# A change to a kernel

A Trainium2 kernel in Tile for eight cores. Each change is traced through the code before it is run; then its result is given, and at the end why.

## The inputs

From the reference program:

~~~python
kernel_name = 'mk_macaron_d2_jaxref_r8_5faf2a'
~~~

The reference program's inputs, by name, type and shape, before any split over the cores:

~~~text
L0_attn_x: bfloat16 [4, 512, 128]
L0_attn_W_DQ: bfloat16 [128, 32]
L0_attn_W_UQ: bfloat16 [32, 128]
L0_attn_W_QR: bfloat16 [32, 64]
L0_attn_W_DKV: bfloat16 [128, 32]
L0_attn_W_UK: bfloat16 [32, 128]
L0_attn_W_UV: bfloat16 [32, 128]
L0_attn_W_KR: bfloat16 [128, 4]
L0_attn_W_O: bfloat16 [128, 128]
L0_ffn_router_w: bfloat16 [128, 8]
L0_ffn_expert_bias: bfloat16 [8]
L0_ffn_w1: bfloat16 [8, 128, 128]
L0_ffn_w2: bfloat16 [8, 128, 128]
L0_ffn_w3: bfloat16 [8, 128, 128]
L0_ffn_sw1: bfloat16 [128, 128]
L0_ffn_sw2: bfloat16 [128, 128]
L0_ffn_sw3: bfloat16 [128, 128]
L1_attn_gate_W: bfloat16 [1152, 128]
L1_attn_value_W: bfloat16 [128, 128]
L1_attn_gamma: bfloat16 [128]
L1_attn_beta: bfloat16 [128]
L1_ffn_W_in: bfloat16 [2040, 128]
L1_ffn_b_in: bfloat16 [2040]
L1_ffn_W_out: bfloat16 [128, 2040]
~~~

## The kernel

This version passes the check below. Parts that the changes do not touch are left out, as marked.

~~~python
import numpy as np
import ml_dtypes
import concourse.bass as bass
from concourse import mybir
F32 = mybir.dt.float32
BF16 = mybir.dt.bfloat16
I32 = mybir.dt.int32
ALU = mybir.AluOpType
ACTF = mybir.ActivationFunctionType
AX = mybir.AxisListType
GROUPS = [list(range(8))]
SHIFTS = (0, -32, -16, -4, -1, 1, 4, 16, 32)
BIG = float(2 ** 20)
SCALE = float(1.0 / np.sqrt(np.float32(12.0)))
HALO = 32
LIM = 76.0 ** 2
def input_shard_spec():
    return {"L0_attn_x": (("core_a", "core_b"), None, None)}
def _tables():
    inv = 10000.0 ** (-np.arange(0, 4, 2, dtype=np.float64) / 4)
    pos = np.arange(512, dtype=np.float64)
    ang = pos[:, None] * inv
    cos, sin = np.cos(ang), np.sin(ang)
    tq = np.ones((32, 512))
    tk = np.ones((32, 512))
    for i in range(2):
        c, s = cos[:, i], sin[:, i]
        for t, (a, b) in enumerate(
            zip([c, c, s, s, s, s, c, c], [c, -s, -c, s, s, c, s, c])
        ):
            tq[8 + 8 * i + t] = a
            tk[8 + 8 * i + t] = b
    blk = lambda t, k: t[:, 128 * k:128 * (k + 1)]
    rope = []
    for order in ((3, 0, 2, 1), (2, 1, 0, 0)):
        q = np.concatenate([blk(tq, k) for k in order[:2]], 1)
        k_ = np.concatenate([blk(tk, k) for k in order], 1)
        rope.append(np.tile(np.concatenate([q, k_], 1), (4, 1)))
    rope = np.stack(rope)
    eye = np.eye(128)
    k_le_q = np.triu(np.ones((128, 128)))
    pa = np.zeros((128, 128))
    pb = np.zeros((128, 128))
    def anc(n):
        out = []
        while n > 0:
            p = (n - 1) // 2
            out.append((p, (n - 1) % 2))
            n = p
        return out
    for n in range(255):
        dst, col = (pa, n) if n < 127 else (pb, n - 127)
        ones = 0
        for a, bit in anc(n):
            dst[a, col] += BIG if bit else -BIG
            ones += bit
        dst[127, col] = -BIG * ones
    pa[:, 127] = 0
    pa[127, 127] = -BIG
    bo = np.zeros((128, 4))
    for r in range(4):
        bo[32 * r:32 * r + 8, r] = 1.0
        bo[32 * r + 8:32 * r + 24, r] = 0.5
    const = np.concatenate([eye, 0.5 * eye, k_le_q, pa, pb, bo, np.ones((128, 124))], 1)
    sel = np.stack([np.tile([1.0, 0.0], (128, 1)), np.tile([0.0, 1.0], (128, 1))])
    keep = np.tril(np.ones((128, 128)))
    one, nil = np.ones((128, 128)), np.zeros((128, 128))
    masks = []
    for lay in (((keep, one, one, one), (nil, keep, nil, nil)), ((keep, one, nil, one), (nil, keep, one, nil))):
        masks.append(np.concatenate([np.concatenate(r, 1) for r in lay], 1))
    amask = (np.stack(masks) - 1.0) * 1e30
    perm = np.zeros((2, 128, 2, 2, 128))
    for h in range(2):
        for t in range(2):
            for tok in range(128):
                b = h if t == 0 else 1 - h
                perm[h, tok, t, b if tok < 64 else 1 - b, tok] = 1.0
    return const, rope, sel, amask, perm.reshape(256, 512)
def kernel(tc, ins, outs):
    nc = tc.nc
    out = outs[0]
    const_np, rope_np, sel_np, amask_np, perm_np = _tables()
    bf = ml_dtypes.bfloat16
    const_d = nc.inline_tensor(const_np.astype(bf), name="kconst")
    rope_d = nc.inline_tensor(rope_np.astype(bf), name="krope")
    sel_d = nc.inline_tensor(sel_np.astype(np.float32), name="ksel")
    perm_d = nc.inline_tensor(perm_np.astype(bf), name="kperm")
    amask_d = nc.inline_tensor(amask_np.astype(bf), name="kamask")
    pid = nc.partition_id()
    hid = pid % 2
    V, A, G, PE = nc.vector, nc.scalar, nc.gpsimd, nc.tensor
    def nosync(later, earlier):
        tc.add_manual_dep(
            later.ins, earlier.ins.name,
            mybir.DependencyInfo(mybir.DependencyClass.NoSync, mybir.DependencyReason.DATA),
            reason="psum group order",
        )
    with (
        tc.sbuf_pool(name="w", bufs=1) as wp,
        tc.sbuf_pool(name="s", bufs=2) as sp,
        tc.psum_pool(name="acc", bufs=1) as ap,
        tc.psum_pool(name="bk", bufs=6) as bp,
    ):
        def wt(shape, dt, name):
            return wp.tile(shape, dt, name=name)
        def bank(shape, dt, name):
            return bp.tile(shape, dt, name=name, tag="bk")
        def st(shape, dt, name, bufs=4):
            return sp.tile(shape, dt, name=name, tag=name.split("@")[0], bufs=bufs)
        wz = wt([128, 512], BF16, "wz")
        V.memset(wz[:], 0.0)
        neghalf = wt([128, 1], F32, "neghalf")
        V.memset(neghalf[:], -0.5)
        A.preload_act_table_set("silu_and_others")
        xall = wt([128, 4, 128], BF16, "xall")
        xv = ins["L0_attn_x"][:, :, :].rearrange("b (k p) d -> p (b k) d", p=128)
        const = wt([128, 768], BF16, "const")
        nc.sync.dma_start(out=xall[:, 2:4, :], in_=xv[:, 2:4, :])
        nc.sync.dma_start(out=xall[:, 0:2, :], in_=xv[:, 0:2, :])
        nc.sync.dma_start(out=const[:, 0:128], in_=const_d[:, 0:128])
        ident = const[:, 0:128]
        halfI = const[:, 128:256]
        tri = const[:, 256:384]
        pathA = const[:, 384:512]
        pathB = const[:, 512:640]
        bo = const[:, 640:644]
        onec = const[:, 644:645]
        rw = wt([128, 8], BF16, "rw")
        eb = wt([128, 8], BF16, "eb")
        w1 = wt([128, 9, 128], BF16, "w1")
        w3 = wt([128, 9, 128], BF16, "w3")
        w2 = wt([128, 9, 128], BF16, "w2")
        def wload(t, n, e0):
            nc.sync.dma_start(out=t[:, e0:e0 + 4, :], in_=ins["L0_ffn_w" + n][e0:e0 + 4, :, :].rearrange("e d h -> d e h"))
        wload(w1, "1", 0)
        wload(w3, "3", 0)
        nc.sync.dma_start(out=rw[:], in_=ins["L0_ffn_router_w"][:, :])
        nc.sync.dma_start(out=eb[:], in_=ins["L0_ffn_expert_bias"][:].partition_broadcast(128))
        wload(w1, "1", 4)
        wload(w3, "3", 4)
        wdq = wt([128, 32], BF16, "wdq")
        wdkv = wt([128, 32], BF16, "wdkv")
        wkr = wt([128, 4], BF16, "wkr")
        wuq = wt([32, 128], BF16, "wuq")
        wqr = wt([32, 64], BF16, "wqr")
        wuk = wt([32, 128], BF16, "wuk")
        wuv = wt([32, 128], BF16, "wuv")
        wo = wt([128, 128], BF16, "wo")
        nc.sync.dma_start(out=w1[:, 8, :], in_=ins["L0_ffn_sw1"][:, :])
        nc.sync.dma_start(out=w3[:, 8, :], in_=ins["L0_ffn_sw3"][:, :])
        wload(w2, "2", 0)
        wload(w2, "2", 4)
        nc.sync.dma_start(out=w2[:, 8, :], in_=ins["L0_ffn_sw2"][:, :])
        small = []
        for t, n in ((wuq, "W_UQ"), (wqr, "W_QR"), (wkr, "W_KR"), (wdq, "W_DQ"), (wdkv, "W_DKV"), (wuk, "W_UK"), (wuv, "W_UV")):
            small.append(nc.gpsimd.dma_start(out=t[:], in_=ins["L0_attn_" + n][:, :]))
        rope = wt([128, 768], BF16, "rope")
        sel = wt([128, 2], F32, "sel")
        win = wt([128, 2, 8, 128], BF16, "win")
        V.memset(win[96:128, 0], 0.0)
        win_d = ins["L1_ffn_W_in"][:, :]
        wout = wt([128, 2040], BF16, "wout")
        brow = wt([16, 128], BF16, "brow")
        bin_d = ins["L1_ffn_b_in"][:]
        for c, off in ((0, 0), (1, 127)):
            rows = 127 + c
            src = win_d[off:off + rows, :]
            src = bass.AP(tensor=src.tensor, offset=src.offset, ap=[[128, rows], [255 * 128, 8], [1, 128]])
            nc.sync.dma_start(out=win[0:rows, c], in_=src)
            src = bin_d[off:off + 128]
            src = bass.AP(tensor=src.tensor, offset=src.offset, ap=[[255, 8], [1, 128]])
            nc.sync.dma_start(out=brow[8 * c:8 * c + 8, :], in_=src)
            if c == 0:
                nc.sync.dma_start(out=rope[:], in_=rope_d[:, :, :].rearrange("h p c -> (h p) c")[bass.ds(hid * 128, 128), :])
                nc.sync.dma_start(out=wout[:], in_=ins["L1_ffn_W_out"][:, :])
                nc.sync.dma_start(out=const[:, 128:768], in_=const_d[:, 128:768])
        perm = wt([128, 2, 256], BF16, "perm")
        nc.sync.dma_start(out=perm[:], in_=perm_d[bass.ds(hid * 128, 128), :].rearrange("p (t c) -> p t c", t=2))
        nc.sync.dma_start(out=wo[:], in_=ins["L0_attn_W_O"][:, :])
        nc.sync.dma_start(out=sel[:], in_=sel_d[:, :, :].rearrange("h p c -> (h p) c")[bass.ds(hid * 128, 128), :])
        gw = wt([128, 9, 128], BF16, "gw")
        vw = wt([128, 128], BF16, "vw")
        gam = wt([128, 128], BF16, "gam")
        bet = wt([128, 128], BF16, "bet")
        def late_loads():
            V.memset(gw[:, 0, 0:1], 0.0)
            g_ = nc.sync.dma_start(out=gw[:], in_=ins["L1_attn_gate_W"][:, :].rearrange("(n e) d -> e n d", n=9))
            for t, src in ((vw, ins["L1_attn_value_W"][:, :]), (gam, ins["L1_attn_gamma"][:].partition_broadcast(128)),
                           (bet, ins["L1_attn_beta"][:].partition_broadcast(128))):
                nosync(nc.sync.dma_start(out=t[:], in_=src), g_)
        rwh = wt([128, 8], BF16, "rwh")
        A.mul(rwh[:], rw[:], 0.5)
        hF = [wt([128, 128], BF16, "hF%d" % i) for i in range(4)]
        for i in range(4):
            V.memset(hF[i][96:128, :], 1.0)
        wuqp = wt([32, 16, 32], BF16, "wuqp")
        V.memset(wuqp[:], 0.0)
        wk = wt([128, 16, 32], BF16, "wk")
        V.memset(wk[:], 0.0)
        zrow = wt([1, 288], BF16, "zrow")
        V.memset(zrow[:], 0.0)
        vext = wt([128, 4, 16, 9], BF16, "vext")
        V.memset(vext[:, :, :, 8:9], 1.0)
        n_warm = [0]
        def warm(n, after=None):
            ps = bank([128, 512], F32, "warm%d" % n_warm[0])
            n_warm[0] += 1
            for _ in range(n):
                m = PE.matmul(ps[:], lhsT=wz[:, 0:128], rhs=wz[:], start=True, stop=True)
                if after is not None:
                    nosync(m, after)
        warm(8)
        last = {}
        def ln_stats(x, name, s6=None):
            mv = st([128, 2], F32, "mv@" + name)
            rs = st([128, 1], F32, "rs@" + name)
            if s6 is None:
                s6 = st([128, 6], F32, "s6@" + name)
                V.bn_stats(s6[:], x)
            V.bn_aggr(mv[:], s6[:])
            V.tensor_scalar(rs[:], mv[:, 1:2], 1e-5, None, op0=ALU.add)
            last["pow"] = G.tensor_tensor(rs[:], rs[:], neghalf[:], op=ALU.pow)
            return mv, rs
        def dum(n, cols=256):
            ps = bank([128, 512], F32, "dum%d" % n_warm[0])
            n_warm[0] += 1
            for _ in range(n):
                PE.matmul(ps[:, 0:cols], lhsT=wz[:, 0:128], rhs=wz[:, 0:cols], start=True, stop=True)
        def ln_x(x, mv, name):
            xm = st([128, 128], BF16, "xm@" + name)
            V.tensor_scalar(xm[:], x, mv[:, 0:1], None, op0=ALU.subtract)
            return xm
        def ln_h(x, name, stats=None, xm=None):
            mv, rs = stats or ln_stats(x, name)
            xm = xm or ln_x(x, mv, name)
            dg = st([128, 128], BF16, "dg@" + name)
            V.tensor_scalar(dg[:], ident, rs[:], None, op0=ALU.mult)
            return xm, dg
        def ln_t(xd, name, dst=None, rows=128, dve=False):
            ps = bank([128, 128], F32, "hTp@" + name)
            PE.matmul(ps[0:rows, :], lhsT=xd[0][:, 0:rows], rhs=xd[1][:], start=True, stop=True)
            if dst is None:
                dst = st([128, 128], BF16, "hT@" + name)[:]
            last[name] = (V.tensor_copy if dve else A.copy)(dst[0:rows], ps[0:rows, :])
            return dst
        def ln_T(x, name, dst=None, prio=0, rows=128):
            with tc.high_priority(offset=prio):
                return ln_t(ln_h(x, name), name, dst, rows)
        def gating(lgp, name, filler):
            mx = st([128, 2], F32, "mx@" + name)
# ... lines 251 to 273 left out
            for t in range(2):
                V.scalar_tensor_tensor(wg[:, t, :], tb[:, t, :], top[:, t, 1:2], sc[:, t, :], op0=ALU.is_ge, op1=ALU.mult)
            return [wg[:, t, :] for t in range(2)]
        PEM = {mybir.EngineType.PE}
        PVM = {mybir.EngineType.PE, mybir.EngineType.DVE}
        PVA = {mybir.EngineType.PE, mybir.EngineType.DVE, mybir.EngineType.Activation}
        def acc(t, name):
            return ap.tile([128, 512], F32, name=name, tag="acc%d" % t)
        def keep(a, n, cols=256):
            for _ in range(n):
                PE.matmul(a[:, 512 - cols:512], lhsT=wz[:, 0:128], rhs=wz[:, 0:cols], start=False, stop=False, skip_group_check=True)
        def moe_pair(xs, hT2, name, xos, ln, order, k, kg, kl):
            hts = [hT2[:, 128 * t:128 * t + 128] for t in range(2)]
            sts = [ln_stats(xs[t], "%s%d" % (ln, t)) for t in range(2)]
            xd = []
# ... lines 289 to 296 left out
            for t in range(2):
                if t == 0:
                    dum(kl, 512)
                ln_t(xd[t], "%s%d" % (ln, t), hts[t])
                dum(2, 128)
            PE.matmul(lgp[:, 0, :], lhsT=hts[0], rhs=rwh[:], start=True, stop=True)
            y = [acc(t, "%s_y%d" % (name, t)) for t in range(2)]
            gg, sab = {}, {}
            def AB(t, e0, mid=None):
                nm = "%s%d%d" % (name, t, e0)
                aps = bank([128, 4, 128], F32, nm + "a")
                bps = bank([128, 4, 128], F32, nm + "b")
                for j in range(4):
                    PE.matmul(aps[:, j, :], lhsT=w1[:, e0 + j, :], rhs=hts[t], start=True, stop=True)
                if mid is not None:
                    mid()
                for j in range(4):
                    PE.matmul(bps[:, j, :], lhsT=w3[:, e0 + j, :], rhs=hts[t], start=True, stop=True)
                sa = st([128, 4, 128], BF16, "sa4@" + nm, 4)
                A.activation(sa[:], aps[:], ACTF.Silu)
                sab[t, e0] = sa, bps
            def GG(t, e0):
                sa, bps = sab[t, e0]
                g = st([128, 4, 128], BF16, "gg4@%s%d%d" % (name, t, e0), 4)
                V.tensor_tensor(g[:], sa[:], bps[:], op=ALU.mult)
                gg[t, e0] = g
            def E8():
                ab = bank([128, 2, 256], F32, name + "ab8")
                PE.matmul(ab[:, 0, :], lhsT=w1[:, 8, :], rhs=hT2[:, :], start=True, stop=True)
                PE.matmul(ab[:, 1, :], lhsT=w3[:, 8, :], rhs=hT2[:, :], start=True, stop=True)
                sa = st([128, 256], BF16, "sa8@" + name, 2)
                A.activation(sa[:], ab[:, 0, :], ACTF.Silu)
                g = st([128, 256], BF16, "gg8@" + name, 2)
                V.tensor_tensor(g[:], sa[:], ab[:, 1, :], op=ALU.mult)
                return g
            def RW(t, e0, E=V):
                nm = "%s%d%d" % (name, t, e0)
                rp = bank([128, 4, 128], F32, nm + "r")
                for j in range(4):
                    PE.matmul(rp[:, j, :], lhsT=wgs[t][:, e0 + j:e0 + j + 1].to_broadcast([128, 128]), rhs=ident, start=True, stop=True)
                R = st([128, 4, 128], BF16, "R@" + nm, 4)
                A.copy(R[:], rp[:])
                g = gg[t, e0]
                return E.tensor_tensor(g[:], g[:], R[:], op=ALU.mult)
            def Y(t, e0):
                for j in range(4):
                    last["y"] = PE.matmul(y[t][:, 0:128], lhsT=gg[t, e0][:, j, :], rhs=w2[:, e0 + j, :], start=False, stop=(e0 == 4 and j == 3), skip_group_check=True)
            AB(0, 0, lambda: PE.matmul(lgp[:, 1, :], lhsT=hts[1], rhs=rwh[:], start=True, stop=True))
            wgs.extend(gating(lgp, name, lambda: None))
            AB(*order[0])
# ... lines 347 to 359 left out
            for t in range(2):
                PE.matmul(y[t][:, 0:128], lhsT=g8[:, 128 * t:128 * t + 128], rhs=w2[:, 8, :], start=True, stop=False, skip_group_check=True)
            Y(0, 0)
            Y(0, 4)
# ... lines 364 to 367 left out
        def flat(a):
            return a.rearrange("p a d -> p (a d)")
        x0 = [flat(xall[:, bass.ds(3 - hid, 1), :]), flat(xall[:, bass.ds(hid, 1), :])]
        x1 = [wt([128, 128], F32, "x1_%d" % t) for t in range(2)]
# ... lines 372 to 393 left out
        wq = wt([128, 512], BF16, "wq")
        A.copy(wq[:], wq_ps[:])
        A.copy(wk[:, :, 0:8], wk_ps[:].rearrange("p (h c) -> p h c", h=16))
        wv_ps = bank([128, 128], F32, "wv_ps")
        PE.matmul(wv_ps[:], lhsT=wdT[:, 1, :], rhs=wuv[:], start=True, stop=True)
        wv = wt([128, 128], BF16, "wv")
        A.copy(wv[:], wv_ps[:])
        wk_f = wk[:].rearrange("p h c -> p (h c)")
        hT = wt([128, 256], BF16, "hTa")
        winT = wt([128, 2, 8, 128], BF16, "winT")
        woutT = wt([128, 2, 8, 128], BF16, "woutT")
        win2 = wt([128, 2, 8, 128], BF16, "win2")
        def wtr(kind, c, q, act=False, after=None):
            ps = bank([128, 4, 128], BF16, "wtr%s%d%d" % (kind, c, q))
            for p in range(4):
                o = 255 * (4 * q + p) + 127 * c
                m = PE.transpose(ps[:, p, :], win2[:, c, 4 * q + p, :] if kind == "i" else wout[:, o:o + 128], ident)
                if after is not None:
                    nosync(m, after)
            last["wtr"] = (A.copy if act else V.tensor_copy)((winT if kind == "i" else woutT)[:, c, 4 * q:4 * q + 4], ps[:])
        def w2sub(c):
            for q in range(4):
                G.tensor_tensor(win2[:, c, 2 * q:2 * q + 2, 0:127], win[:, c, 2 * q:2 * q + 2, 0:127],
                                win[:, c, 2 * q:2 * q + 2, 127:128].to_broadcast([128, 2, 127]), op=ALU.subtract)
        QT = wt([128, 4, 256], BF16, "QT")
        QD = wt([128, 4, 128], BF16, "QD")
        KT = wt([128, 4, 256], BF16, "KT")
        KP = wt([128, 4, 256], BF16, "KP")
        hP = wt([128, 256], BF16, "hP")
        def proj(dst, col, w, src, tab, name):
            ps = bank([128, 4, 128], F32, name)
            for g in range(4):
                PE.matmul(ps[:, g, :], lhsT=w[:, 128 * g:128 * g + 128], rhs=src, start=True, stop=True)
            return V.tensor_tensor(dst[:, :, col:col + 128], ps[:], tab.unsqueeze(1).to_broadcast([128, 4, 128]), op=ALU.mult)
        def vproj(src, kb0, name):
            ps = bank([128, 2, 128], F32, name)
            for j in range(2):
                PE.matmul(ps[:, j, :], lhsT=src[:, 128 * j:128 * j + 128], rhs=wv[:], start=True, stop=True)
            V.tensor_copy(vext[:, kb0:kb0 + 2, :, 0:8], ps[:].rearrange("p j (h d) -> p j h d", h=16))
        o0t = acc(0, "oacc0")
        o0 = o0t[:, 0:144].rearrange("p (h c) -> p h c", h=16)
        o1 = ap.tile([128, 2, 16, 9], F32, name="oacc1", tag="acc1")
        def S(K, kc, Q, qc, half, name):
# ... lines 437 to 445 left out
            for i in range(2):
# ... lines 447 to 451 left out
                pts.append(pt)
            return pts
        def PV(pts, half, o, kb):
            for i in range(2):
                for g in range(4):
                    h = 4 * g + 2 * half + i
                    PE.matmul(o[:, h, :], lhsT=pts[i][:, g, :], rhs=vext[:, kb, h, :], start=False, stop=False, skip_group_check=True)
        x1m = wt([128, 2, 128], F32, "x1m")
        sq = wt([128, 4, 768], BF16, "sq")
# ... lines 461 to 464 left out
        with tc.manual_schedule(engines={mybir.EngineType.PE, mybir.EngineType.DVE, mybir.EngineType.Pool}):
            def kp(t):
                proj(KT, 128 * t, wk_f, hT[:, 128 * t:128 * t + 128], rope[:, 256 + 128 * t:384 + 128 * t], "kp%d" % t)
            def qp(t):
                proj(QT, 128 * t, wq, hT[:, 128 * t:128 * t + 128], rope[:, 128 * t:128 * t + 128], "qp%d" % t)
            st0 = ln_stats(x1[0][:], "ln20")
            st1 = ln_stats(x1[1][:], "ln21")
            xd0 = ln_x(x1[0][:], st0[0], "ln20")
            xd1 = ln_x(x1[1][:], st1[0], "ln21")
            PE.matmul(o0t[:, 0:144], lhsT=zrow[:, 0:128], rhs=zrow[:, 0:144], start=True, stop=False, skip_group_check=True)
            PE.matmul(o1[:].rearrange("p a h c -> p (a h c)"), lhsT=zrow[:, 0:128], rhs=zrow[:], start=True, stop=False, skip_group_check=True)
            keep(o0t, 6)
            xd0 = ln_h(x1[0][:], "ln20", st0, xd0)
# ... lines 478 to 490 left out
            nosync(pl, last["ln21"])
            sh = (pid // 2) * 2 + 1 - hid
            ev = [e[:, bass.ds(sh, 1), :].rearrange("p a f -> p (a f)") for e in evs]
            es = wt([128, 2, 128], BF16, "es")
            kp(1)
            late_loads()
            keep(o0t, 3)
            def mask(E, pts):
                for pt in pts:
                    E.tensor_tensor(pt[:], pt[:], tri.unsqueeze(1).to_broadcast([128, 4, 128]), op=ALU.mult)
            def sqr(E, n, X, c):
                E.tensor_tensor(sq[:, :, n:n + 128], X[:, :, c:c + 128], X[:, :, c:c + 128], op=ALU.mult)
# ... lines 503 to 525 left out
            ss0 = S(KT, 128, QT, 128, 0, "ass")
            proj(KP, 0, wk_f, hP[:, 0:128], rope[:, 512:640], "kpp0")
            PV(ll0, 0, o0, 0)
            mask(V, ll1)
            keep(o0t, 1)
            ss1 = S(KT, 128, QT, 128, 1, "ass")
            proj(KP, 128, wk_f, es[:, 1, :], rope[:, 640:768], "kpp1")
            PV(ls0, 0, o0, 1)
            V.tensor_tensor(sq[:, :, 512:768], KP[:], KP[:], op=ALU.mult)
# ... lines 535 to 565 left out
            for t in (1, 0):
                V.tensor_scalar(osb[t][:], o1[:, 1], sel[:, t:t + 1], None, op0=ALU.mult)
            on = wt([128, 2, 128], BF16, "on")
            tot = [st([128, 16, 9], F32, "tot@%d" % t, 2) for t in range(2)]
            rc = [st([128, 16, 1], F32, "rc@%d" % t) for t in range(2)]
            def fin(t, k):
                ot = o0 if t == 0 else o1[:, 0]
                if k == 0:
                    V.tensor_tensor(tot[t][:], osb[t][:], ot, op=ALU.add)
                elif k == 1:
                    V.reciprocal(rc[t][:], tot[t][:, :, 8:9])
                else:
                    V.tensor_tensor(on[:, t, :].rearrange("p (h d) -> p h d", h=16), tot[t][:, :, 0:8],
                                    rc[t][:].to_broadcast([128, 16, 8]), op=ALU.mult)
# ... lines 580 to 583 left out
            PE.transpose(bps_[:], brow[:], ident[0:16, 0:16])
            A.copy(win2[:, :, :, 127], bps_[:].rearrange("p (c k) -> p c k", c=2))
            wtr("o", 0, 0, True)
            PV(lp1, 1, o0, 3)
# ... lines 588 to 591 left out
        flag = nc.values_load(cnt[0:1, 0:1], min_val=0, max_val=16)
        with tc.If(flag < 16, preferred_fallthrough_block=False):
            am = wt([128, 2, 512], BF16, "am")
            nc.sync.dma_start(out=am[:], in_=amask_d[:, :, :].rearrange("h p c -> (h p) c")[bass.ds(hid * 128, 128), :].rearrange("p (t c) -> p t c", t=2))
            QTf = QT[:].rearrange("p g c -> p (g c)")
            KTf = KT[:].rearrange("p g c -> p (g c)")
            KPf = KP[:].rearrange("p g c -> p (g c)")
            vf = vext[:].rearrange("p k h c -> p k (h c)")
            with tc.For_i(0, 4, 1) as gi:
# ... lines 601 to 608 left out
                for t in range(2):
                    for r in range(4):
                        nmn = "%d_%d" % (t, r)
                        ps = bank([128, 512], F32, "fs" + nmn)
                        PE.matmul(ps[:], lhsT=Qc[32 * r:32 * r + 32, 128 * t:128 * t + 128], rhs=Kc[32 * r:32 * r + 32, :], start=True, stop=True)
                        scr = st([128, 512], F32, "fsc@" + nmn, 2)
                        V.tensor_scalar(scr[:], ps[:], -80.0, 80.0, op0=ALU.max, op1=ALU.min)
                        V.tensor_tensor(scr[:], scr[:], am[:, t, :], op=ALU.add)
                        fm = st([128, 2], F32, "fm@" + nmn, 2)
# ... lines 618 to 633 left out
        gwT = wt([128, 9, 128], BF16, "gwT")
        vwT = wt([128, 128], BF16, "vwT")
        with tc.manual_schedule(engines={mybir.EngineType.PE, mybir.EngineType.Activation}):
            oT_ps = bank([128, 2, 128], F32, "oT_ps")
            oT = wt([128, 256], BF16, "oT")
            pr = bank([128, 2, 128], F32, "pr")
            for t in (1, 0):
                tp_ = PE.matmul(oT_ps[:].rearrange("p s c -> p (s c)"), lhsT=on[:, t, :], rhs=perm[:, t, :], start=(t == 1), stop=(t == 0))
                if t == 1:
                    nosync(A.preload_act_table_set("silu_and_others"), tp_)
# ... lines 644 to 656 left out
        def m2_gate():
            dum(3, 512)
        def m2_fill():
            wtr("i", 1, 1, True)
            wtr("o", 1, 0, True)
            wtr("o", 0, 1, True)
            wtr("o", 1, 1, True)
        with tc.manual_schedule(engines=PVA):
            moe_pair([x2[:, t, :] for t in range(2)], hT3, "m2", [x3[t][:] for t in range(2)], "ln3", ((0, 4), (1, 0)), m2_fill, m2_gate, 1)
        def fff_pair(xs, name, hs, outs_, k0, stats=None, hooks=None):
            y = [acc(t, "%s_y%d" % (name, t)) for t in range(2)]
            hts, lg, act = {}, {}, {}
            def L(t, q, c):
                p = bank([128, 4, 128], F32, "%s%d%d%d" % (name, t, q, c))
                first = None
                for j in range(4):
                    m = PE.matmul(p[:, j, :], lhsT=winT[:, c, 4 * q + j, :], rhs=hts[t], start=(j == 0), stop=False, skip_group_check=True)
                    if first is None:
                        first = m
                    else:
                        nosync(m, first)
                lg[t, q, c] = p
            def D(t, q):
                dec = st([128, 4, 128], BF16, "dec@%s%d%d" % (name, t, q), 4)
                V.tensor_scalar(dec[:], lg[t, q, 0][:], 0.0, None, op0=ALU.is_gt)
                act[t, q] = st([128, 2, 4, 128], BF16, "act@%s%d%d" % (name, t, q), 4)
                return dec
            def P(t, q, c, dec):
                PE.matmul(lg[t, q, c][:], lhsT=(pathA, pathB)[c], rhs=dec[:], start=False, stop=True, skip_group_check=True)
                A.activation(act[t, q][:, c], lg[t, q, c][:], ACTF.Silu)
            def Y(t, q, c):
                for j in range(4):
                    PE.matmul(y[t][:, 0:128], lhsT=act[t, q][:, c, j, :], rhs=woutT[:, c, 4 * q + j, :],
                              start=(q == 0 and j == 0 and c == 0), stop=(q == 1 and j == 3 and c == 1), skip_group_check=True)
            def res(t):
                with tc.high_priority(offset=60):
                    V.scalar_tensor_tensor(outs_[t], y[t][:, 0:128], 0.5, xs[t], op0=ALU.mult, op1=ALU.add)
# ... lines 694 to 702 left out
            with tc.high_priority(offset=60):
                hts[0] = ln_t(xd[0], name + "n0", hs[0][:], 127)
            dum(1, 256)
            L(0, 0, 0)
# ... lines 707 to 712 left out
            if hooks is None:
                with tc.high_priority(offset=60):
                    hts[1] = ln_t(xd[1], name + "n1", hs[1][:], 127)
                L(0, 1, 1)
                L(1, 0, 0)
                P(0, 0, 0, d00)
                P(0, 0, 1, d00)
            else:
                L(0, 1, 1)
                with tc.high_priority(offset=60):
                    hts[1] = ln_t(xd[1], name + "n1", hs[1][:], 127)
                P(0, 0, 0, d00)
                P(0, 0, 1, d00)
# ... lines 726 to 740 left out
                Y(0, 1, 0)
                Y(0, 1, 1)
                res(0)
                Y(1, 0, 0)
                Y(1, 0, 1)
                Y(1, 1, 0)
                Y(1, 1, 1)
                res(1)
            else:
                Y(0, 0, 0)
                Y(0, 0, 1)
                L(1, 0, 1)
                Y(0, 1, 0)
                Y(0, 1, 1)
                res(0)
                hooks[0]()
                P(1, 0, 0, d10)
                P(1, 0, 1, d10)
                L(1, 1, 1)
                P(1, 1, 0, d11)
                P(1, 1, 1, d11)
                Y(1, 0, 0)
                Y(1, 0, 1)
                Y(1, 1, 0)
                hooks[1]()
                Y(1, 1, 1)
                hooks[2]()
                res(1)
        x4 = [wt([128, 128], F32, "x4_%d" % t) for t in range(2)]
        vx = wt([128, 256 + 2 * HALO], BF16, "vx")
        edge = wt([128, 2 * HALO], BF16, "edge")
        edges = wt([128, 8, 2 * HALO], BF16, "edges")
        ORDER = (1, 2, 3, 4, 5, 6, 7, 8)
        ths = []
        xb4 = []
        x5 = [wt([128, 128], F32, "x5_%d" % t) for t in range(2)]
        o = [acc(t, "go%d" % t) for t in range(2)]
        pgs = [wt([128, 9, 128], BF16, "pg%d" % t) for t in range(2)]
        base = [HALO, HALO + 128]
        hop = [192, -64]
        def vtok(t, s_):
            v0 = vx[:, base[t] + s_:base[t] + s_ + 64]
            return bass.AP(tensor=v0.tensor, offset=v0.offset, ap=[list(v0.ap[0]), [hop[t], 2], [1, 64]])
        def vsum(t, cs=None, first=True):
            if first:
                PE.matmul(o[t][:, 0:128], lhsT=wz[:, 0:128], rhs=wz[:, 0:128], start=True, stop=False, skip_group_check=True)
            for c, n in cs or [(c, n) for c in range(2) for n in range(9)]:
                if True:
                    c0 = base[t] + SHIFTS[n] + c * hop[t]
                    PE.matmul(o[t][64 * c:64 * c + 64, 0:128], lhsT=vx[:, c0:c0 + 64], rhs=halfI, start=False, stop=False, skip_group_check=True)
        def prod(t, n0):
            v0 = vx[:, base[t] + SHIFTS[n0]:base[t] + SHIFTS[n0] + 64]
            v2 = bass.AP(tensor=v0.tensor, offset=v0.offset, ap=[list(v0.ap[0]), [SHIFTS[n0 + 1] - SHIFTS[n0], 2], [hop[t], 2], [1, 64]])
            sl = slice(n0 - 1, n0 + 1)
            V.tensor_tensor(pgs[t][:, sl, :].rearrange("p s (c k) -> p s c k", c=2),
                            ths[t][:, sl, :].rearrange("p s (c k) -> p s c k", c=2), v2, op=ALU.mult)
        def half(n0, c):
            s0, ds_ = SHIFTS[n0], SHIFTS[n0 + 1] - SHIFTS[n0]
            v0 = vx[:, base[0] + s0 + c * hop[0]:base[0] + s0 + c * hop[0] + 64]
            v2 = bass.AP(tensor=v0.tensor, offset=v0.offset, ap=[list(v0.ap[0]), [ds_, 2], [1, 64]])
            V.tensor_tensor(pgs[0][:, n0 - 1:n0 + 1, 64 * c:64 * c + 64], ths[0][:, n0 - 1:n0 + 1, 64 * c:64 * c + 64], v2, op=ALU.mult)
        def psum(t, slots, last_=False):
            for i in slots:
                PE.matmul(o[t][:, 0:128], lhsT=pgs[t][:, i, :], rhs=halfI, start=False, stop=(last_ and i == slots[-1]), skip_group_check=True)
        def two(a):
            return a.rearrange("p (c k) -> p c k", c=2)
        hts = []
        def vproj5(t, hT):
            vps = bank([128, 128], F32, "vps%d" % t)
            PE.matmul(vps[:], lhsT=vwT[:], rhs=hT, start=True, stop=True)
            return vps
        def gates(t):
            hT = hts[t]
            th = wt([128, 9, 128], BF16, "gth%d" % t)
            ths.append(th)
            for q in range(2):
                gp = bank([128, 4, 128], F32, "gp%d%d" % (t, q))
                for j in range(4):
                    PE.matmul(gp[:, j, :], lhsT=gwT[:, ORDER[4 * q + j], :], rhs=hT, start=True, stop=True)
                A.activation(th[:, 4 * q:4 * q + 4, :], gp[:], ACTF.Tanh, scale=0.5)
            gp = bank([128, 128], F32, "gp%d2" % t)
            PE.matmul(gp[:], lhsT=gwT[:, 0, :], rhs=hT, start=True, stop=True)
            A.activation(th[:, 8, :], gp[:], ACTF.Tanh, scale=0.5)
            xb = wt([128, 128], F32, "xb4_%d" % t)
            G.tensor_tensor(xb[:], x4[t][:], bet[:], op=ALU.add)
            xb4.append(xb)
        def mid(t):
            V.tensor_tensor(two(pgs[t][:, 8, :]), two(ths[t][:, 8, :]), vtok(t, 0), op=ALU.mult)
        l5 = {}
        def h0():
            l5["st"] = ln_stats(x4[0][:], "ln50")
            l5["xd"] = ln_h(x4[0][:], "ln50", l5["st"], ln_x(x4[0][:], l5["st"][0], "ln50"))
        def h1():
            hts.append(ln_t(l5["xd"], "ln50"))
        def h2():
            l5["vps"] = vproj5(0, hts[0])
        INT = [(0, n) for n in (0, 5, 6, 7, 8)] + [(1, n) for n in (0, 1, 2, 3, 4)]
        EDG = [(0, n) for n in (1, 2, 3, 4)] + [(1, n) for n in (5, 6, 7, 8)]
        with tc.manual_schedule(engines=PVM):
            ylast = last["y"]
            for k, n in ((4, 4), (0, 4)):
                ps = bank([128, 4, 128], BF16, "gwTp%d" % k)
                for i in range(n):
                    nosync(PE.transpose(ps[:, i, :], gw[:, k + i, :], ident), ylast)
                A.copy(gwT[:, k:k + n], ps[:])
            ps = bank([128, 2, 128], BF16, "gvTp")
            PE.transpose(ps[:, 0, :], gw[:, 8, :], ident)
            PE.transpose(ps[:, 1, :], vw[:], ident)
            A.copy(gwT[:, 8, :], ps[:, 0, :])
            A.copy(vwT[:], ps[:, 1, :])
            fff_pair([x3[t][:] for t in range(2)], "f1", hF[0:2], [x4[t][:] for t in range(2)], 4, None, (h0, h1, h2))
            vps = l5["vps"]
            V.tensor_copy(edge[:, 0:HALO], vps[:, 0:HALO])
            V.tensor_copy(edge[:, HALO:2 * HALO], vps[:, 128 - HALO:128])
            with tc.collective(replica_groups=GROUPS, shared_outs=[edges[:]], sems=1) as cc:
                (recv,) = cc.sems
                inc = cc.remote_dma_broadcast_einops(edges[:], edge[:], remote_sem=recv, repeat="R p f -> S p R f")
                cc.wait_inc(recv, inc, acquire=[edges[:]])
            gates(0)
            s61 = st([128, 6], F32, "s6@ln51")
            V.bn_stats(s61[:], x4[1][:])
            V.tensor_copy(vtok(0, 0), two(vps[:]))
            st1 = ln_stats(x4[1][:], "ln51", s61)
            xm1 = ln_x(x4[1][:], st1[0], "ln51")
            dum(3, 512)
            xd1 = ln_h(x4[1][:], "ln51", st1, xm1)
            hts.append(ln_t(xd1, "ln51"))
            dum(1, 256)
            vps = vproj5(1, hts[1])
            mid(0)
            V.tensor_copy(vtok(1, 0), two(vps[:]))
            gates(1)
            vsum(1)
            for n in (5, 7):
                half(n, 0)
            for n in (1, 3):
                half(n, 1)
            vsum(0, INT)
            ex_ = edges[:, bass.ds((pid // 2) * 2 + 1 - hid, 1), :].rearrange("p a f -> p (a f)")
            V.tensor_copy(vx[:, 0:HALO], ex_[:, HALO:2 * HALO])
            V.tensor_copy(vx[:, HALO + 256:2 * HALO + 256], ex_[:, 0:HALO])
            for n in (1, 3):
                half(n, 0)
            for n in (5, 7):
                half(n, 1)
            vsum(0, EDG, False)
            psum(0, (8, 0, 1, 2, 3, 4, 5, 6, 7), True)
            prod(1, 1)
            prod(1, 3)
            def sx(x, nm_):
                s6 = st([128, 6], F32, "s6@" + nm_)
                V.bn_stats(s6[:], x)
                return s6
            def ag(s6, nm_):
                mv = st([128, 2], F32, "mv@" + nm_)
                V.bn_aggr(mv[:], s6[:])
                return mv
            def rsq(mv, nm_):
                rs = st([128, 1], F32, "rs@" + nm_)
                V.tensor_scalar(rs[:], mv[:, 1:2], 1e-5, None, op0=ALU.add)
                G.tensor_tensor(rs[:], rs[:], neghalf[:], op=ALU.pow)
                return rs
            us = [st([128, 128], F32, "u@%d" % t, 2) for t in range(2)]
            def mku(t, mv):
                V.scalar_tensor_tensor(us[t][:], o[t][:, 0:128], mv[:, 0:1], gam[:], op0=ALU.subtract, op1=ALU.mult)
            def mkx(t, rs):
                V.scalar_tensor_tensor(x5[t][:], us[t][:], rs[:], xb4[t][:], op0=ALU.mult, op1=ALU.add)
            def mkm(t, mv):
                xm = st([128, 128], BF16, "xm@f2n%d" % t)
                V.tensor_scalar(xm[:], x5[t][:], mv[:, 0:1], None, op0=ALU.subtract)
                return xm
            def mkd(t, rs):
                dg = st([128, 128], BF16, "dg@f2n%d" % t)
                V.tensor_scalar(dg[:], ident, rs[:], None, op0=ALU.mult)
                return dg
            a0 = sx(o[0][:, 0:128], "lng0")
            prod(1, 5)
            m0 = ag(a0, "lng0")
            prod(1, 7)
            r0 = rsq(m0, "lng0")
            mid(1)
            psum(1, tuple(range(9)), True)
            dum(6, 512)
            mku(0, m0)
            a1 = sx(o[1][:, 0:128], "lng1")
            mkx(0, r0)
            m1_ = ag(a1, "lng1")
            r1 = rsq(m1_, "lng1")
            a0 = sx(x5[0][:], "f2n0")
            f0 = ag(a0, "f2n0")
            r0 = rsq(f0, "f2n0")
            mku(1, m1_)
            xm0 = mkm(0, f0)
            mkx(1, r1)
            dg0 = mkd(0, r0)
            a1 = sx(x5[1][:], "f2n1")
            f1_ = ag(a1, "f2n1")
            r1 = rsq(f1_, "f2n1")
            xm1 = mkm(1, f1_)
        ress = [wt([128, 128], BF16, "res%d" % t) for t in range(2)]
        with tc.manual_schedule(engines=PVM):
            fff_pair([x5[t][:] for t in (0, 1)], "f2", hF[2:4], [ress[t][:] for t in (0, 1)], 0, ((xm0, dg0), lambda: (xm1, mkd(1, r1))))
        blk = ((3, -2), (0, 2))
        allr = [wt([64, 8, 2, 128], BF16, "allr%d" % t) for t in range(2)]
        with tc.collective(replica_groups=GROUPS, shared_outs=[a[:] for a in allr], sems=2) as cc:
            incs = {t: cc.remote_dma_broadcast_einops(allr[t][:], ress[t][:], remote_sem=cc.sems[t], repeat="R (q e) f -> S q R e f", sizes={"e": 2})
                    for t in (0, 1)}
            for t in (0, 1):
                cc.wait_inc(cc.sems[t], incs[t], acquire=[allr[t][:]])
        for t in (0, 1):
            for u_ in range(2):
                b0, bs = blk[u_ if t == 0 else 1 - u_]
                src = allr[t][32 * u_:32 * u_ + 32].rearrange("q (b h) e f -> q h b (e f)", h=2)
                o0_ = out[:, :, :]
                off = o0_.offset + (b0 * 128 + 64 * u_) * 128
                if bs > 0:
                    dst = bass.AP(tensor=o0_.tensor, offset=off, ap=[[256, 32], [bs * 16384, 8], [1, 256]])
                    nc.sync.dma_start(out=dst, in_=allr[t][32 * u_:32 * u_ + 32].rearrange("q r e f -> q r (e f)"))
                else:
                    for h in range(2):
                        dst = bass.AP(tensor=o0_.tensor, offset=off + h * bs * 16384, ap=[[256, 32], [65536, 4], [1, 256]])
                        (nc.scalar, nc.gpsimd)[h].dma_start(out=dst, in_=src[:, h])
~~~

## The check

Each version is built for the chip and then run in the instruction-level simulator with its race detector on. The run must end, and the outputs must be finite and agree with the reference within bounds. A version can fail by a data race, a semaphore race, a deadlock, NaN or inf, wrong values, a read of memory that it has not written, or a refusal by the build. The simulator fills memory that was never written with NaN and refuses most reads of bytes that still belong to an earlier tile. Tile gives a tile its slot at its first write; tiles of one tag take their slots in the order in which the code first writes them, while other ready work may be reordered; a deadlock over slots is found when the kernel is built. The race detector takes semaphore waits and drains, with what follows from them, as order. Queue order serves between TensorE's matmuls and transposes, except in the row-tile case below; on another engine it does not order a compute instruction's write after an earlier compute instruction's read, whatever the distance. It also counts as data races, when nothing orders them, two engines on one PSUM bank and 32-partition quadrant, reads included; two matmuls from different row tiles of one tiling mode into one bank and quadrant; and two Pool instructions in which different Q7 cores both read or both write the same 16 partitions, the cores being counted from each operand's start partition. A wait on an engine's compute instruction covers its earlier compute instructions. Most reads of SBUF or PSUM bytes last written under another tensor's name are refused, padding included.

## Change 1, to the kernel above

~~~diff
--- before.py
+++ after.py
@@ -75,16 +75,23 @@
             for tok in range(128):
                 b = h if t == 0 else 1 - h
                 perm[h, tok, t, b if tok < 64 else 1 - b, tok] = 1.0
-    return const, rope, sel, amask, perm.reshape(256, 512)
+    pos = [np.concatenate([np.arange(64), 192 + np.arange(64)]), np.concatenate([128 + np.arange(64), 64 + np.arange(64)])]
+    band = np.zeros((128, 2, 2, 128))
+    for i in range(2):
+        for o in range(2):
+            for sh in SHIFTS:
+                band[:, i, o, :] += 0.5 * (pos[i][:, None] == pos[o][None, :] + sh)
+    return const, rope, sel, amask, perm.reshape(256, 512), band.reshape(128, 512)
 def kernel(tc, ins, outs):
     nc = tc.nc
     out = outs[0]
-    const_np, rope_np, sel_np, amask_np, perm_np = _tables()
+    const_np, rope_np, sel_np, amask_np, perm_np, band_np = _tables()
     bf = ml_dtypes.bfloat16
     const_d = nc.inline_tensor(const_np.astype(bf), name="kconst")
     rope_d = nc.inline_tensor(rope_np.astype(bf), name="krope")
     sel_d = nc.inline_tensor(sel_np.astype(np.float32), name="ksel")
     perm_d = nc.inline_tensor(perm_np.astype(bf), name="kperm")
+    band_d = nc.inline_tensor(band_np.astype(bf), name="kband")
     amask_d = nc.inline_tensor(amask_np.astype(bf), name="kamask")
     pid = nc.partition_id()
     hid = pid % 2
@@ -178,6 +185,10 @@
         nc.sync.dma_start(out=perm[:], in_=perm_d[bass.ds(hid * 128, 128), :].rearrange("p (t c) -> p t c", t=2))
         nc.sync.dma_start(out=wo[:], in_=ins["L0_attn_W_O"][:, :])
         nc.sync.dma_start(out=sel[:], in_=sel_d[:, :, :].rearrange("h p c -> (h p) c")[bass.ds(hid * 128, 128), :])
+        band = wt([128, 2, 2, 128], BF16, "band")
+        nc.sync.dma_start(out=band[:], in_=band_d[:, :].rearrange("p (i o c) -> p i o c", i=2, o=2))
+        vz = wt([128, 192], BF16, "vz")
+        G.memset(vz[:], 0.0)
         gw = wt([128, 9, 128], BF16, "gw")
         vw = wt([128, 128], BF16, "vw")
         gam = wt([128, 128], BF16, "gam")
@@ -781,13 +792,18 @@
         def vtok(t, s_):
             v0 = vx[:, base[t] + s_:base[t] + s_ + 64]
             return bass.AP(tensor=v0.tensor, offset=v0.offset, ap=[list(v0.ap[0]), [hop[t], 2], [1, 64]])
-        def vsum(t, cs=None, first=True):
-            if first:
-                PE.matmul(o[t][:, 0:128], lhsT=wz[:, 0:128], rhs=wz[:, 0:128], start=True, stop=False, skip_group_check=True)
-            for c, n in cs or [(c, n) for c in range(2) for n in range(9)]:
-                if True:
-                    c0 = base[t] + SHIFTS[n] + c * hop[t]
-                    PE.matmul(o[t][64 * c:64 * c + 64, 0:128], lhsT=vx[:, c0:c0 + 64], rhs=halfI, start=False, stop=False, skip_group_check=True)
+        vt = [wt([128, 128], BF16, "vt%d" % t) for t in range(2)]
+        def vtproj(t):
+            ps = bank([128, 128], F32, "vtp%d" % t)
+            PE.matmul(ps[:], lhsT=hts[t], rhs=vwT[:], start=True, stop=True)
+            G.tensor_copy(vt[t][:], ps[:])
+        def vsum(t):
+            for i in range(2):
+                PE.matmul(o[t][:, 0:128], lhsT=band[:, i, t, :], rhs=vt[i][:], start=(i == 0), stop=False, skip_group_check=True)
+        def vedge():
+            for c, n in EDG:
+                c0 = 32 + 64 * c + SHIFTS[n]
+                PE.matmul(o[0][64 * c:64 * c + 64, 0:128], lhsT=vz[:, c0:c0 + 64], rhs=halfI, start=False, stop=False, skip_group_check=True)
         def prod(t, n0):
             v0 = vx[:, base[t] + SHIFTS[n0]:base[t] + SHIFTS[n0] + 64]
             v2 = bass.AP(tensor=v0.tensor, offset=v0.offset, ap=[list(v0.ap[0]), [SHIFTS[n0 + 1] - SHIFTS[n0], 2], [hop[t], 2], [1, 64]])
@@ -834,7 +850,6 @@
             hts.append(ln_t(l5["xd"], "ln50"))
         def h2():
             l5["vps"] = vproj5(0, hts[0])
-        INT = [(0, n) for n in (0, 5, 6, 7, 8)] + [(1, n) for n in (0, 1, 2, 3, 4)]
         EDG = [(0, n) for n in (1, 2, 3, 4)] + [(1, n) for n in (5, 6, 7, 8)]
         with tc.manual_schedule(engines=PVM):
             ylast = last["y"]
@@ -859,6 +874,7 @@
             gates(0)
             s61 = st([128, 6], F32, "s6@ln51")
             V.bn_stats(s61[:], x4[1][:])
+            vtproj(0)
             V.tensor_copy(vtok(0, 0), two(vps[:]))
             st1 = ln_stats(x4[1][:], "ln51", s61)
             xm1 = ln_x(x4[1][:], st1[0], "ln51")
@@ -870,20 +886,23 @@
             mid(0)
             V.tensor_copy(vtok(1, 0), two(vps[:]))
             gates(1)
-            vsum(1)
+            vtproj(1)
             for n in (5, 7):
                 half(n, 0)
             for n in (1, 3):
                 half(n, 1)
-            vsum(0, INT)
+            vsum(0)
+            vsum(1)
             ex_ = edges[:, bass.ds((pid // 2) * 2 + 1 - hid, 1), :].rearrange("p a f -> p (a f)")
             V.tensor_copy(vx[:, 0:HALO], ex_[:, HALO:2 * HALO])
             V.tensor_copy(vx[:, HALO + 256:2 * HALO + 256], ex_[:, 0:HALO])
+            G.tensor_copy(vz[:, 0:HALO], ex_[:, HALO:2 * HALO])
+            G.tensor_copy(vz[:, 192 - HALO:192], ex_[:, 0:HALO])
             for n in (1, 3):
                 half(n, 0)
             for n in (5, 7):
                 half(n, 1)
-            vsum(0, EDG, False)
+            vedge()
             psum(0, (8, 0, 1, 2, 3, 4, 5, 6, 7), True)
             prod(1, 1)
             prod(1, 3)
@@ -913,12 +932,12 @@
                 dg = st([128, 128], BF16, "dg@f2n%d" % t)
                 V.tensor_scalar(dg[:], ident, rs[:], None, op0=ALU.mult)
                 return dg
+            prod(1, 5)
             a0 = sx(o[0][:, 0:128], "lng0")
-            prod(1, 5)
+            prod(1, 7)
             m0 = ag(a0, "lng0")
-            prod(1, 7)
+            mid(1)
             r0 = rsq(m0, "lng0")
-            mid(1)
             psum(1, tuple(range(9)), True)
             dum(6, 512)
             mku(0, m0)
~~~

### Trace

1. Diff, hunk by hunk.
 - `_tables` gains `pos` and `band` (128×2×2×128) and returns a sixth value, `band.reshape(128, 512)`.
 - `kernel` unpacks `band_np` and adds the inline DRAM tensor `kband`.
 - New SBUF tiles are `band` [128,2,2,128] BF16 loaded on the sync queue, and `vz` [128,192] BF16 zeroed by `G.memset`.
 - The old `vsum` with its zeroing matmul and shifted matmuls goes. New are tiles `vt[0..1]` [128,128] BF16, `vtproj(t)` (one `bk` bank, a matmul, a `G.tensor_copy`), a two-matmul `vsum(t)`, and `vedge()` into `o[0]`.
 - `INT` is deleted; `EDG` stays.
 - `vtproj(0)` follows `V.bn_stats(s61[:], x4[1][:])`.
 - `vtproj(1)` replaces the early `vsum(1)`; `vsum(0)` and `vsum(1)` follow the `half` calls; two `G.tensor_copy` fill the ends of `vz`; `vedge()` replaces `vsum(0, EDG, False)`.
 - `prod(1, 5)`, `prod(1, 7)` and `mid(1)` shift by a place among the statistics.

2. Does the table agree with the token layout? `base = [HALO, HALO + 128]` and `hop = [192, -64]` put tile 0 at positions 0..63 and 192..255, and tile 1 at 128..191 and 64..127. `pos` lists exactly these. The old matmul gave output token p, chunk c, the value at position p + SHIFTS[n] times 0.5. `band` holds 0.5 where `pos[i][k] == pos[o][m] + sh`, with k the contraction row and m the output column, as `lhsT` needs. For output position 0 and shift −32 no row matches, so only the halo term is missing. At position 130 with shift −4 the row for 126 in tile 1 matches. At position 255, shift 32 gives 287, again halo. The nine shifts are distinct, so no entry is doubled, and 0.5 is exact in BF16. The table is right.

3. Is the projection's orientation right? `vproj5` computes `vwT.T @ hT`, features by tokens. `PE.matmul(ps[:], lhsT=hts[t], rhs=vwT[:], ...)` computes `hT.T @ vwT`, tokens by features. `vsum` then contracts tokens: `lhsT=band[:, i, t, :]`, `rhs=vt[i][:]`, both [128,128], both BF16, into 128 FP32 columns. Shapes and meaning agree with the old `o[t]`.

4. Are the halo windows right? `vz` holds positions −32..−1 in columns 0..31, zeros in 32..159, and 256..287 in 160..191. For c=0 the starts are 32−32=0, 16, 28 and 31; the last window ends at column 94. For c=1 they are 96+1=97, 100, 112 and 128; the last ends at 191. Output 63 of c=1 with shift 1 reads column 97+63=160, which is position 256. The window at 128 is [128,192), exactly the end of the tile. Interior columns are zero, so nothing already covered by `band` is counted twice. No access leaves the tile.

5. Who writes the new bytes before the first read? `band` comes from its DMA, and the view `"p (i o c) -> p i o c"` of 512 columns with i=2, o=2 leaves c=128. `vz` is zeroed whole by `G.memset`, then its ends are copied from `edges`, which the collective's `cc.wait_inc(..., acquire=[edges[:]])` precedes. Both writers are Pool instructions starting at partition 0, so each Q7 core keeps its own 16 partitions. `edges` and `vz` are SBUF, so these two Pool copies are legal. `hts[0]` is appended in `h1`, inside `fff_pair`, whose body is partly left out, but `h2` already reads it there; `hts[1]` is appended before `vtproj(1)`. `vwT` is written by `A.copy(vwT[:], ps[:, 1, :])` earlier. `EDG` is assigned before `vedge()` is called, so the closure resolves.

6. Accumulation in `o[0]`: `start=(i == 0)` on a 128-column, 128-partition output clears the bits of the bank over all four quadrants and then sets the bits of columns 0..127. The second `vsum` matmul, `vedge` and `psum(0, ...)` have `start=False` and add in those columns. `vedge` uses 128-row operands with outputs at partitions 0 and 64: different column tiles, one row tile. `o[1]` is another tag and therefore another bank. The groups do not disturb each other.

7. Moves near the end: `psum(1, tuple(range(9)), True)` reads slots 0..8 of `pgs[1]`; `prod(1,1)`, `prod(1,3)`, `prod(1,5)`, `prod(1,7)` and `mid(1)` all stand before it still. `m0` is made before `rsq(m0, "lng0")`. Nothing is read earlier than its writer.

8. Operand legality of the evacuation in `vtproj`. The lines are `ps = bank([128, 128], F32, "vtp%d" % t)`, the matmul, and `G.tensor_copy(vt[t][:], ps[:])`. Where does `ps` live? `bank` returns `bp.tile(...)`, and `bp` is `tc.psum_pool(name="bk", bufs=6)`, so `ps` is PSUM, as a matmul output must be. Which engine is `G`? `V, A, G, PE = nc.vector, nc.scalar, nc.gpsimd, nc.tensor` makes it GpSimd. It is named explicitly, not `nc.any`, so no choice of engine can send the copy elsewhere. The Trainium skill, in "PSUM — Partial Sum Buffer", states that GpSimd has no PSUM port for reading or writing and that a GpSimd instruction with a PSUM operand fails the compiler's verifier.

9. Could other `G` uses in the printed code suggest otherwise? `G.tensor_tensor(rs[:], ...)` works on SBUF statistics, `w2sub` on `win` and `win2`, and the one in `gates` on `x4` and `bet`, all SBUF. `proj`, `vproj`, `ln_t` and `vps` evacuate PSUM through `V` or `A` only. So the copy in `vtproj` is a first of its kind in the printed lines, and both calls, t=0 and t=1, carry it unconditionally. The fault does not depend on schedule or data.

10. Remaining places. SBUF grows by 1024 (`band`) + 384 (`vz`) + 512 (`vt`) = 1920 bytes per partition, and the total cannot be formed with lines left out. Each `vtp` bank is one more `bk` tile, released after its copy; that reader is the illegal instruction itself.

11. Weighing: the algebra of `band`, the halo windows, the accumulation bits and the moved `prod` calls all close. The one fault found is the GpSimd read of a PSUM bank in `vtproj`, certain on every schedule and met before any simulation. The forecast is that the build refuses the kernel at that operand.

Verdict before the run: the build refuses it (chance of passing: 2 in 100).

### Result

The version was refused by the build.

~~~text
ValueError: I-1561 (InstTensorCopy): ins[0], tensor 'vtp0_1559', is in PSUM, which the Pool engine (nc.gpsimd) cannot read or write, and the compiler refuses it. Issue this instruction on nc.vector or nc.scalar, or give it a tensor in SBUF
~~~

## Trying a fix

Step 8 found this: `vtp0_1559` is the bank `ps` of `vtproj(0)`, and `ins[0]` is its read by `G.tensor_copy`. The repair must evacuate it on an engine with PSUM access. ScalarE serves, and its copy stays outside the manual PE and DVE order. One line mends both calls.

~~~diff
--- before.py
+++ after.py
@@ -797,5 +797,5 @@
             ps = bank([128, 128], F32, "vtp%d" % t)
             PE.matmul(ps[:], lhsT=hts[t], rhs=vwT[:], start=True, stop=True)
-            G.tensor_copy(vt[t][:], ps[:])
+            A.copy(vt[t][:], ps[:])
         def vsum(t):
             for i in range(2):
~~~

`A.copy` may read the FP32 bank and write BF16 to SBUF, as `ln_t` does; the other new Pool operands are in SBUF. The copy needs only its own matmul, so the `bk` slot comes free without waiting on DVE. The risks are the 1920 added bytes per partition, the Pool copies from `edges` with a dynamic index, and the left-out lines. None looks likely to fail, so a pass is expected. Chance of passing: 84 in 100.

The patched version passed the check.

The patch cures the fault: the build accepts the kernel and the check passes, so the 1920 added bytes fit. The patched version was not run on a chip. It adds no order beyond what the copy needs, and `band`, `vz` and `vedge` stay. Given up is Pool as the evacuating engine; ScalarE now carries both copies beside the `Tanh` work of `gates`. `V.tensor_copy` on the same line would be another mend, untried.

## Why change 1 failed

The rule stands in the refusal and in the Trainium skill's page "PSUM — Partial Sum Buffer": GpSimd neither reads nor writes PSUM, and the verifier refuses an instruction of it with a PSUM operand. Before the change the lines were safe because `V.tensor_copy` brought `vps` out of PSUM into `vx`, and the old `vsum` read `vx` in SBUF; no Pool instruction stood on that path.

On a chip. The build refuses this version, so no program exists and nothing reaches a chip.

The trace in hindsight. The forecast of a refusal was right. Step 8 decided it, and step 9 rightly found that the printed lines evacuate PSUM elsewhere only through `V` or `A`. The patched version's pass also bears out steps 2 to 7 in the simulator, since `band`, `vedge` and the moved `prod` calls stay in it, and it settles the space total that step 10 left open. Step 5 noted that part of `fff_pair` is left out but rested on the printed `h1` and `h2`.

To carry over. When a change adds an instruction, look up the pool of each operand and the engine bound to the short name: a `G` instruction may not take a PSUM operand, as input or as output.
